# A change to a kernel

A Trainium2 kernel in Tile for eight cores. Each change is traced through the code before it is run; then its result is given, and at the end why.

## The inputs

From the reference program:

~~~python
kernel_name = 'mk_hybrid_d1_jaxref_r8_67a14b'
~~~

The reference program's inputs, by name, type and shape, before any split over the cores:

~~~text
L0_attn_a_x: bfloat16 [2, 2048, 128]
L0_attn_a_norm_w: bfloat16 [128]
L0_attn_a_in_proj_w: bfloat16 [772, 128]
L0_attn_a_conv_w: bfloat16 [256, 4]
L0_attn_a_conv_b: bfloat16 [256]
L0_attn_a_A_log: bfloat16 [4]
L0_attn_a_D: bfloat16 [4]
L0_attn_a_dt_bias: bfloat16 [4]
L0_attn_a_out_proj_w: bfloat16 [128, 256]
L0_attn_b_Wq: bfloat16 [128, 128]
L0_attn_b_Wk: bfloat16 [128, 128]
L0_attn_b_Wv: bfloat16 [128, 128]
L0_attn_b_Wo: bfloat16 [128, 128]
L0_ffn_norm_g: bfloat16 [128]
L0_ffn_norm_b: bfloat16 [128]
L0_ffn_slot_g: bfloat16 [128]
L0_ffn_slot_b: bfloat16 [128]
L0_ffn_scale: bfloat16 [1]
L0_ffn_slot_embeds: bfloat16 [16, 64, 128]
L0_ffn_Wg: bfloat16 [16, 128, 256]
L0_ffn_bg: bfloat16 [16, 256]
L0_ffn_Wu: bfloat16 [16, 128, 256]
L0_ffn_bu: bfloat16 [16, 256]
L0_ffn_Wd: bfloat16 [16, 256, 128]
L0_ffn_bd: bfloat16 [16, 128]
~~~

## The kernel

This version passes the check below.

~~~python
import numpy as np
import ml_dtypes
from concourse import masks, mybir
import concourse.bass as bass
A = mybir.ActivationFunctionType
O = mybir.AluOpType
AX = mybir.AxisListType
BF = mybir.dt.bfloat16
F32 = mybir.dt.float32
ALL8 = [list(range(8))]
EXPSET = "natural_log_exp_and_others"
NEGBIG = -30000.0
def input_shard_spec():
    e8 = ("core_a", "core_b", "hbm")
    return {
        "L0_attn_a_x": ("core_a", ("core_b", "hbm"), None),
        "L0_ffn_slot_embeds": (e8, None, None),
        "L0_ffn_Wg": (e8, None, None),
        "L0_ffn_bg": (e8, None),
        "L0_ffn_Wu": (e8, None, None),
        "L0_ffn_bu": (e8, None),
        "L0_ffn_Wd": (e8, None, None),
        "L0_ffn_bd": (e8, None),
    }
def _consts():
    k = np.arange(128)[:, None]
    t = np.arange(128)[None, :]
    cols = {}
    cols["tri"] = np.concatenate([(k <= t), np.ones((128, 384))], axis=1)
    cols["ntri"] = -1.0 * (k <= t)
    cols["suf"] = (k > t)
    cols["neg"] = NEGBIG * (k > t)
    cols["bmask"] = np.repeat((k // 8) == np.arange(16)[None, :], 9, axis=1)
    cols["tri64"] = ((k % 64) <= np.arange(64)[None, :])
    cols["hm"] = ((k // 8) % 4 == np.arange(4)[None, :])
    off, parts, at = {}, [], 0
    for n, v in cols.items():
        v = np.asarray(v, np.float32)
        off[n] = (at, v.shape[1])
        at += v.shape[1]
        parts.append(v)
    return np.concatenate(parts, axis=1).astype(ml_dtypes.bfloat16), off
def _sels():
    sel = np.zeros((4, 640))
    for i in range(4):
        sel[i, i * 128:(i + 1) * 128] = 1
    sel[0, 512:576] = 1
    sel[1, 576:640] = 1
    return sel.astype(ml_dtypes.bfloat16)
def _table():
    t = np.zeros((8, 36), np.float32)
    for p in range(8):
        q, b = p % 4, p // 4
        if q:
            t[p, p - 1] = 1
        for j in range(4):
            for i in range(4):
                t[p, 8 + j * 4 + i] = 1.0 if j < i < q else 0.0
            t[p, 24 + j] = 0.0 if j < q else NEGBIG
            t[p, 28 + j] = 1.0 if j < q else 0.0
    return t
def kernel(tc, ins, outs):
    nc = tc.nc
    V, S, G, P = nc.vector, nc.scalar, nc.gpsimd, nc.tensor
    out = outs[0]
    I = lambda n: ins["L0_" + n]
    cdata, coff = _consts()
    cdram = nc.inline_tensor(cdata, name="k_consts")
    sdram = nc.inline_tensor(_sels(), name="k_sels")
    tdram = nc.inline_tensor(_table(), name="k_table")
    pid = nc.partition_id()
    bat = pid // 4
    with (
        tc.sbuf_pool(name="sb", bufs=1) as sb,
        tc.manual_schedule(engines={mybir.EngineType.Activation}),
    ):
        pp = None
        cnt = [0]
        nb1 = [8]
        def T(shape, dt=BF, name=None):
            cnt[0] += 1
            return sb.tile(shape, dt, name=name or f"t{cnt[0]}")
        def PS1(shape, dt=F32):
            cnt[0] += 1
            return pp.tile(shape, dt, name=f"p{cnt[0]}", tag="b1", bufs=nb1[0])
        def PS2(shape, dt=F32):
            cnt[0] += 1
            return pp.tile(shape, dt, name=f"p{cnt[0]}", tag="b2", bufs=2)
        def PSA(shape=None):
            cnt[0] += 1
            return pp.tile([128, 512], F32, name=f"p{cnt[0]}", tag="acc", bufs=2)
        def PSL(shape, dt=F32):
            cnt[0] += 1
            return pp.tile(shape, dt, name=f"p{cnt[0]}", tag="L", bufs=4)
        mm = lambda o, l, r, s=True, e=True: P.matmul(o, lhsT=l, rhs=r, start=s, stop=e)
        def gather(dst, src, pattern="R p f -> S p R f", a2a=False):
            with tc.collective(replica_groups=ALL8, shared_outs=[dst], sems=1) as cc:
                kw = {"rearrange": pattern} if a2a else {"repeat": pattern}
                inc = cc.remote_dma_broadcast_einops(dst, src, remote_sem=cc.sems[0], **kw)
                cc.wait_inc(cc.sems[0], inc, acquire=[dst])
        x0 = T([128, 4, 128], BF, "x0")
        nc.sync.dma_start(out=x0[:], in_=I("attn_a_x")[0].rearrange("(p j) d -> p j d", p=128))
        win = T([128, 6, 128], BF, "win")
        nc.sync.dma_start(out=win[:], in_=I("attn_a_in_proj_w")[0:768, :].rearrange("(c p) d -> p c d", p=128))
        cst = T([128, cdata.shape[1]], BF, "cst")
        convw = T([128, 2, 4], BF, "convw")
        nc.sync.dma_start(out=convw[:], in_=I("attn_a_conv_w")[:, :].rearrange("(c p) k -> p c k", p=128))
        vec = T([128, 8], BF, "vec")
        def col(dst, src, q=nc.sync):
            q.dma_start(out=dst, in_=src)
        col(vec[:, 0:1], I("attn_a_norm_w")[:].unsqueeze(1))
        wdt = T([4, 128], BF, "wdt")
        nc.sync.dma_start(out=wdt[:], in_=I("attn_a_in_proj_w")[768:772, :])
        nc.sync.dma_start(out=cst[:], in_=cdram[:, :])
        alog = T([128, 3, 4], BF, "alog")
        col(alog[:, 0, :], I("attn_a_A_log")[:].unsqueeze(0).broadcast_to([128, 4]))
        col(alog[:, 1, :], I("attn_a_dt_bias")[:].unsqueeze(0).broadcast_to([128, 4]))
        S.preload_act_table_set(EXPSET)
        cb = T([128, 4], F32, "cb")
        E1, E2 = 1e-5, 1e-6
        for i, v in enumerate([E1, E1 * E2, E1 * E1, 0.0]):
            G.memset(cb[:, i:i + 1], v)
        idt = T([128, 128], BF, "idt")
        masks.make_identity(nc, idt[:])
        ident = idt[:]
        tbl = T([128, 36], F32, "tbl")
        G.dma_start(out=tbl[:], in_=tdram[bass.ds(pid, 1), :].broadcast_to([128, 36]))
        convb = T([128, 2], BF, "convb")
        col(convb[:], I("attn_a_conv_b")[:].rearrange("(c p) -> p c", p=128), G)
        se = T([128, 128], BF, "se")
        G.dma_start(out=se[:], in_=I("ffn_slot_embeds")[:, :, :].rearrange("e s d -> (e s) d"))
        col(vec[:, 3:4], I("ffn_slot_g")[:].unsqueeze(1), G)
        col(vec[:, 4:5], I("ffn_slot_b")[:].unsqueeze(1), G)
        col(vec[:, 5:6], I("ffn_scale")[:].unsqueeze(0).broadcast_to([128, 1]), G)
        col(alog[:, 2, :], I("attn_a_D")[:].unsqueeze(0).broadcast_to([128, 4]))
        wout = T([128, 256], BF, "wout")
        nc.sync.dma_start(out=wout[:], in_=I("attn_a_out_proj_w")[:, :])
        for i, n in enumerate(["ffn_norm_g", "ffn_norm_b"]):
            col(vec[:, 1 + i:2 + i], I(n)[:].unsqueeze(1))
        sels = T([4, 640], BF, "sels")
        nc.sync.dma_start(out=sels[:], in_=sdram[:, :])
        wg = T([128, 2, 256], BF, "wg")
        wu = T([128, 2, 256], BF, "wu")
        wd = T([128, 2, 2, 128], BF, "wd")
        nc.sync.dma_start(out=wg[:], in_=I("ffn_Wg")[:, :, :].rearrange("e d f -> d e f"))
        nc.sync.dma_start(out=wu[:], in_=I("ffn_Wu")[:, :, :].rearrange("e d f -> d e f"))
        nc.sync.dma_start(out=wd[:], in_=I("ffn_Wd")[:, :, :].rearrange("e (t p) o -> p e t o", p=128))
        bgu = T([4, 2, 128], BF, "bgu")
        nc.sync.dma_start(out=bgu[:, 0, :], in_=I("ffn_bg")[:, :].rearrange("e (t p) -> (e t) p", p=128))
        nc.sync.dma_start(out=bgu[:, 1, :], in_=I("ffn_bu")[:, :].rearrange("e (t p) -> (e t) p", p=128))
        bdr = T([2, 128], BF, "bdr")
        nc.sync.dma_start(out=bdr[:], in_=I("ffn_bd")[:, :])
        wqkvo = T([128, 4, 128], BF, "wqkvo")
        for i, n in enumerate("qkvo"):
            nc.sync.dma_start(out=wqkvo[:, i, :], in_=I("attn_b_W" + n)[:, :])
        K = {n: cst[:, a:a + w] for n, (a, w) in coff.items()}
        def stats_j(st, mv, xt, j):
            V.bn_stats(st[:, j, :], xt[:, j, :])
            V.bn_aggr(mv[:, j, :], st[:, j, :])
        def stats(xt):
            st = T([128, 4, 6], F32)
            mv = T([128, 4, 2], F32)
            for j in range(4):
                stats_j(st, mv, xt, j)
            return mv
        def rsq(var, n, mult, bias):
            ln = T([128, n], F32)
            r = T([128, n], F32)
            S.activation(ln[:], var, A.Ln, bias=bias, scale=mult)
            S.activation(r[:], ln[:], A.Exp, scale=-0.5)
            return r
        ALLE = {mybir.EngineType.DVE, mybir.EngineType.PE}
        nat = lambda ap: ap.rearrange("p (a b) -> p b a", b=4)
        def stats_pair(st, mv, xt, q, mid=lambda: None):
            for j in (2 * q, 2 * q + 1):
                V.bn_stats(st[:, j, :], xt[:, j, :])
                if j % 2 == 0:
                    mid()
            for j in (2 * q, 2 * q + 1):
                V.bn_aggr(mv[:, j, :], st[:, j, :])
        with (
            tc.psum_pool(name="ps1", bufs=1) as pp,
            tc.manual_schedule(engines=ALLE),
        ):
            wT = T([128, 4, 128], BF, "wT")
            wdtT = T([128, 4], BF, "wdtT")
            nwb = T([128, 1], F32, "nwb")
            nw = nwb[:]
            vf = T([128, 8], F32, "vf")
            cwf = T([128, 2, 4], F32, "cwf")
            cvf = T([128, 4], F32, "cvf")
            xnT = T([128, 515], BF, "xnT")
            xnt = xnT[:, 3:515]
            mv0 = stats(x0)
            r2 = rsq(mv0[:, :, 1], 4, 1.0 + E2, cb[:, 1:2])
            pw = PS1([128, 512], BF)
            for i, c in enumerate([0, 1, 4, 5]):
                P.transpose(pw[:, 128 * i:128 * i + 128], win[:, c, :], ident)
            pd = PS1([128, 4], BF)
            P.transpose(pd[:], wdt[:], ident[0:4, 0:4])
            pwm = PS1([128, 512])
            for _ in range(3):
                mm(pwm[:], ident, win[:, 0:4, :].rearrange("p c d -> p (c d)"))
            V.tensor_copy(cwf[:], convw[:])
            V.tensor_copy(nwb[:], vec[:, 0:1])
            nmr = T([128, 4], F32)
            xn = T([128, 4, 128], BF, "xn")
            px = [PS1([128, 4, 128]) for _ in range(2)]
            dg = T([128, 2, 4, 128], BF, "dg")
            wx = T([128, 2, 4, 128], BF, "wx")
            def dgk(c, k):
                V.tensor_scalar(dg[:, c, k, :], ident, cwf[:, c, k:k + 1], None, op0=O.mult)
                mm(px[c][:, k, :], win[:, 2 + c, :], dg[:, c, k, :])
            for k in range(3):
                dgk(0, k)
            V.scalar_tensor_tensor(nmr[:], mv0[:, :, 0], -1.0, r2[:], op0=O.mult, op1=O.mult)
            for j in (0, 2):
                V.tensor_scalar(xn[:, j, :], x0[:, j, :], mv0[:, j, 0:1], r2[:, j:j + 1], op0=O.subtract, op1=O.mult)
            for j in (1, 3):
                S.activation(xn[:, j, :], x0[:, j, :], A.Identity, bias=nmr[:, j:j + 1], scale=r2[:, j:j + 1])
            V.tensor_scalar(wT[:].rearrange("p a b -> p (a b)"), pw[:], nw, None, op0=O.mult)
            V.tensor_scalar(wdtT[:], pd[:], nw, None, op0=O.mult)
            dgk(0, 3)
            pt = PS1([128, 4, 128], BF)
            for j in (0, 2, 1, 3):
                P.transpose(pt[:, j, :], xn[:, j, :], ident)
            for _ in range(2):
                mm(pwm[:], ident, win[:, 0:4, :].rearrange("p c d -> p (c d)"))
            S.activation(wx[:, 0], px[0][:], A.Copy, scale=nw)
            hsend = T([128, 4], BF, "hsend")
            V.tensor_copy(hsend[:], pt[:, :, 127])
            hrec = T([128, 8, 4], BF, "hrec")
            with tc.high_priority():
                gather(hrec[:], hsend[:])
            V.tensor_copy(nat(xnt), pt[:])
            nA = T([128, 4], F32, "nA")
            S.activation(nA[:], alog[:, 0, :], A.Exp)
            r1 = rsq(mv0[:, :, 1], 4, 1.0, cb[:, 0:1])
            st = T([128, 6], F32)
            smv = T([128, 2], F32)
            V.bn_stats(st[:], se[:])
            V.bn_aggr(smv[:], st[:])
            sr = rsq(smv[:, 1:2], 1, 1.0, cb[:, 0:1])
            pdt = PS1([128, 4, 4])
            for j in range(4):
                mm(pdt[:, j, :], xnt[:, 128 * j:128 * j + 128], wdtT[:])
            pbt = PS1([128, 4, 128])
            for j in range(4):
                mm(pbt[:, j, :], xnt[:, 128 * j:128 * j + 128], wT[:, 2, :])
            u = T([128, 4, 4], F32)
            V.tensor_tensor(u[:], pdt[:], alog[:, 1, :].unsqueeze(1).broadcast_to([128, 4, 4]), op=O.add)
            ua = T([128, 4, 4], F32)
            S.activation(ua[:], u[:], A.Abs)
            S.activation(ua[:], ua[:], A.Exp, scale=-1.0)
            S.activation(ua[:], ua[:], A.Ln, bias=1.0)
            for k in range(2):
                dgk(1, k)
            hm1 = T([128, 3, 8], F32)
            V.tensor_tensor(hm1[:], hrec[:, :, 1:4].rearrange("p r f -> p f r"),
                            tbl[:, 0:8].unsqueeze(1).broadcast_to([128, 3, 8]), op=O.mult)
            hm2 = T([128, 3], F32)
            V.tensor_reduce(hm2[:], hm1[:], axis=AX.X, op=O.add)
            V.tensor_copy(xnT[:, 0:3], hm2[:])
            dt = T([128, 4, 4], F32, "dt")
            V.scalar_tensor_tensor(dt[:], u[:], 0.0, ua[:], op0=O.max, op1=O.add)
            a = T([128, 4, 4], BF, "a")
            V.scalar_tensor_tensor(a[:], dt[:], -1.0, nA[:].unsqueeze(1).broadcast_to([128, 4, 4]), op0=O.mult, op1=O.mult)
            abig = T([128, 16, 64], BF, "abig")
            G.tensor_copy(abig[:], a[:].rearrange("p j h -> p (j h)").unsqueeze(2).broadcast_to([128, 16, 64]))
            al = lambda j, c: abig[:, 4 * j + 2 * c:4 * j + 2 * c + 2, :].rearrange("p h d -> p (h d)")
            pxc = [PS1([128, 512]) for _ in range(2)]
            def conv(c):
                for k in (3, 2, 1, 0):
                    mm(pxc[c][:], wx[:, c, k, :], xnT[:, k:k + 512], k == 3, k == 0)
            conv(0)
            ones = K["tri"][:, 128:256]
            tri = K["tri"][:, 0:128]
            pW = PS1([128, 4, 4, 4])
            mm(pW[:], K["suf"], a[:].unsqueeze(2).broadcast_to([128, 4, 4, 4]), True, False)
            for m in range(1, 4):
                mm(pW[:, 0:m, m:4, :], ones, a[:, m, :].unsqueeze(1).unsqueeze(1).broadcast_to([128, m, 4 - m, 4]), False, m == 3)
            pT = PS1([128, 4])
            for j in range(4):
                mm(pT[:], ones, a[:, j, :], j == 0, j == 3)
            W = T([128, 4, 4, 4], F32, "W")
            S.activation(W[:], pW[:], A.Exp)
            for k in range(2, 4):
                dgk(1, k)
            V.tensor_scalar(wx[:, 1].rearrange("p k d -> p (k d)"), px[1][:].rearrange("p k d -> p (k d)"), nw, None, op0=O.mult)
            conv(1)
            V.tensor_copy(cvf[:, 0:2], convb[:])
            for hh in range(2):
                V.tensor_copy(cvf[64 * hh:64 * hh + 64, 2:4], alog[64 * hh:64 * hh + 64, 2, hh::2])
            rp = T([128, 4], F32)
            nm = T([128, 4], F32)
            V.tensor_scalar(rp[:], r1[:], 1.0, None, op0=O.add)
            V.scalar_tensor_tensor(nm[:], mv0[:, :, 0], -1.0, r1[:], op0=O.mult, op1=O.mult)
            xres = T([128, 4, 128], F32, "xres")
            for j in range(4):
                G.tensor_scalar(xres[:, j, :], x0[:, j, :], rp[:, j:j + 1], nm[:, j:j + 1], op0=O.mult, op1=O.add)
            Btok = T([128, 4, 128], BF, "Btok")
            V.tensor_copy(Btok[:], pbt[:])
            WD = T([128, 4, 4], F32, "WD")
            V.tensor_tensor(WD[:], W[:, :, 3, :], dt[:], op=O.mult)
            pb = PS1([128, 512])
            mm(pb[:], wT[:, 2, :], xnt)
            pc = PS1([128, 512])
            mm(pc[:], wT[:, 3, :], xnt)
            BT = T([128, 512], BF, "BT")
            CT = T([128, 512], BF, "CT")
            pz = [PS1([128, 512]) for _ in range(2)]
            for c in range(2):
                mm(pz[c][:], wT[:, c, :], xnt)
            spf = T([128, 132], F32, "spl")
            V.tensor_copy(spf[:, 128:132], pT[:])
            dD = T([128, 2, 128], BF, "dD")
            for c in range(2):
                V.tensor_scalar(dD[:, c, :], ident, cvf[:, 2 + c:3 + c], None, op0=O.mult)
            xcT = T([128, 2, 512], BF, "xcT")
            zs = T([128, 2, 512], BF, "zs")
            for c in range(2):
                S.activation(xcT[:, c, :], pxc[c][:], A.Silu, bias=cvf[:, c:c + 1])
            S.copy(CT[:], pc[:])
            for c in range(2):
                S.activation(zs[:, c, :], pz[c][:], A.Silu)
            S.preload_act_table_set(EXPSET)
            V.tensor_copy(vf[:, 1:6], vec[:, 1:6])
            seh = T([128, 128], BF)
            V.tensor_scalar(seh[:], se[:], smv[:, 0:1], sr[:], op0=O.subtract, op1=O.mult)
            sgb = T([128, 2], F32)
            V.scalar_tensor_tensor(sgb[:], vf[:, 3:5], -1.0, vf[:, 5:6].broadcast_to([128, 2]), op0=O.mult, op1=O.mult)
            pse = PS1([128, 128], BF)
            P.transpose(pse[:], seh[:], ident)
            seT1 = T([128, 128], BF, "seT1")
            V.tensor_scalar(seT1[:], pse[:], sgb[:, 0:1], sgb[:, 1:2], op0=O.mult, op1=O.add)
            seT = T([128, 8, 128], BF, "seT")
            gather(seT[:], seT1[:])
            V.tensor_copy(BT[:], pb[:])
            pxt = PS1([128, 4, 2, 128], BF)
            for c in range(2):
                for j in range(4):
                    P.transpose(pxt[:, j, c, :], xcT[:, c, 128 * j:128 * j + 128], ident)
            pG = PS1([128, 4, 128])
            pLs = {}
            def decay(j):
                pLs[j] = PS1([128, 4, 128])
                mm(pLs[j][:], K["ntri"], a[:, j, :].unsqueeze(2).broadcast_to([128, 4, 128]), True, False)
                mm(pLs[j][:], ident, K["neg"].unsqueeze(1).broadcast_to([128, 4, 128]), False, False)
                for h in range(4):
                    mm(pLs[j][:, h, :], a[:, j, h:h + 1].broadcast_to([128, 128]), tri, False, h == 3)
            for j in range(4):
                mm(pG[:, j, :], BT[:, 128 * j:128 * j + 128], CT[:, 128 * j:128 * j + 128])
            decay(0)
            pxv = pxt[:].rearrange("p j c (g d) -> p (j c g) d", g=2)
            dxe = T([128, 4, 4, 64], BF, "dxe")
            dtx = T([128, 4, 4, 64], BF, "dtx")
            pS = PS1([128, 256])
            for q in range(2):
                V.tensor_tensor(dxe[:, 2 * q:2 * q + 2].rearrange("p j h d -> p (j h) d"), pxv[:, 8 * q:8 * q + 8],
                                WD[:, 2 * q:2 * q + 2].rearrange("p j h -> p (j h)").unsqueeze(2).broadcast_to([128, 8, 64]), op=O.mult)
                for j in (2 * q, 2 * q + 1):
                    mm(pS[:], Btok[:, j, :], dxe[:, j].rearrange("p h d -> p (h d)"), j == 0, j == 3)
            Es = {0: T([128, 4, 128], BF)}
            S.activation(Es[0][:], pLs[0][:], A.Exp)
            S.copy(spf[:].bitcast(BF)[:, 0:256], pS[:])
            srf = T([128, 8, 132], F32, "srec")
            with tc.high_priority():
                gather(srf[:], spf[:])
            decay(1)
            W2 = T([128, 4, 4, 4], F32, "W2")
            srec = srf[:].bitcast(BF)
            V.tensor_tensor(dtx[:].rearrange("p j h d -> p (j h) d"), pxv,
                            dt[:].rearrange("p j h -> p (j h)").unsqueeze(2).broadcast_to([128, 16, 64]), op=O.mult)
            Gs = T([128, 4, 128], BF, "Gs")
            V.tensor_copy(Gs[:], pG[:])
            M = T([128, 4, 4, 128], BF, "M")
            Es[1] = T([128, 4, 128], BF)
            S.activation(Es[1][:], pLs[1][:], A.Exp)
            S.copy(W2[:], W[:])
            dxl = [T([128, j, 4, 64], BF, f"dxl{j}") for j in range(1, 4)]
            for j in range(1, 4):
                G.tensor_tensor(dxl[j - 1][:], dtx[:, 0:j], W2[:, 0:j, j - 1, :].unsqueeze(3).broadcast_to([128, j, 4, 64]), op=O.mult)
            for j in range(4):
                if j > 1:
                    Es[j] = T([128, 4, 128], BF)
                    S.activation(Es[j][:], pLs[j][:], A.Exp)
                V.tensor_tensor(M[:, j], Es[j][:], Gs[:, j, :].unsqueeze(1).broadcast_to([128, 4, 128]), op=O.mult)
                if j < 2:
                    decay(j + 2)
            Rz = T([128, 2, 512], BF, "Rz")
            Rc = T([128, 2, 512], BF, "Rc")
            for c in range(2):
                pR = PS1([128, 512])
                for j in range(4):
                    mm(pR[:, 128 * j:128 * j + 128], al(j, c), tri)
                S.activation(Rz[:, c, :], pR[:], A.Exp)
            Tl = srec[:, bass.ds(bat * 4, 4), 256:264].bitcast(F32)
            wm = T([128, 3, 4, 4], F32)
            V.tensor_tensor(wm[:], Tl.rearrange("p i h -> p h i").unsqueeze(1).broadcast_to([128, 3, 4, 4]),
                            tbl[:, 8:20].rearrange("p (j i) -> p j i", i=4).unsqueeze(2).broadcast_to([128, 3, 4, 4]), op=O.mult)
            wsum = T([128, 3, 4], F32)
            V.tensor_reduce(wsum[:], wm[:], axis=AX.X, op=O.add)
            V.tensor_tensor(wsum[:], wsum[:], tbl[:, 24:27].unsqueeze(2).broadcast_to([128, 3, 4]), op=O.add)
            wx3 = T([128, 3, 4], F32)
            S.activation(wx3[:], wsum[:], A.Exp)
            py = [PS1([128, 512]) for _ in range(2)]
            for c in range(2):
                mm(py[c][:], dD[:, c, :], xcT[:, c, :], True, False)
            for j in range(4):
                for h in range(4):
                    mm(py[h // 2][64 * (h % 2):64 * (h % 2) + 64, 128 * j:128 * j + 128], dtx[:, j, h, :], M[:, j, h, :], False, j == 3)
            for c in range(2):
                pR2 = PS1([128, 512])
                for j in range(4):
                    mm(pR2[:, 128 * j:512], al(j, c), K["tri"][:, 0:512 - 128 * j], j == 0, j == 3)
                S.activation(Rc[:, c, :], pR2[:], A.Exp)
            for c in range(2):
                G.tensor_tensor(Rc[:, c, :], Rc[:, c, :], zs[:, c, :], op=O.mult)
            V.tensor_tensor(Rz[:], Rz[:], zs[:], op=O.mult)
            hw = T([128, 3, 4, 64], BF)
            V.tensor_tensor(hw[:], srec[:, bass.ds(bat * 4, 3), 0:256].rearrange("p j (h d) -> p j h d", h=4),
                            wx3[:].unsqueeze(3).broadcast_to([128, 3, 4, 64]), op=O.mult)
            hin = T([128, 256], BF, "hin")
            hwf = hw[:].rearrange("p j h d -> p j (h d)")
            V.tensor_tensor(hin[:], hwf[:, 0, :], hwf[:, 1, :], op=O.add)
            V.tensor_tensor(hin[:], hin[:], hwf[:, 2, :], op=O.add)
            Hl = T([128, 3, 256], BF, "Hl")
            for q, js in enumerate(((1, 2), (3,))):
                pH = PS1([128, len(js), 256])
                for j in js:
                    for jj in range(j):
                        mm(pH[:, j - js[0], :], Btok[:, jj, :], dxl[j - 1][:, jj].rearrange("p h d -> p (h d)"), jj == 0, jj == j - 1)
                S.copy(Hl[:, js[0] - 1:js[-1], :], pH[:])
            po = PS1([128, 2, 128], BF)
            for c in range(2):
                P.transpose(po[:, c, :], wout[:, 128 * c:128 * c + 128], ident)
            woT = T([128, 2, 128], BF, "woT")
            S.copy(woT[:], po[:])
            ya = T([128, 2, 512], BF, "ya")
            yb = T([128, 2, 512], BF, "yb")
            yc = T([128, 2, 512], BF, "yc")
            G.memset(yb[:, :, 0:128], 0.0)
            for c in range(2):
                V.tensor_tensor(ya[:, c, :], py[c][:], zs[:, c, :], op=O.mult)
            for c in range(2):
                pyc = PS1([128, 512])
                mm(pyc[:], hin[:, 128 * c:128 * c + 128], CT[:])
                V.tensor_tensor(yc[:, c, :], pyc[:], Rc[:, c, :], op=O.mult)
            for c in range(2):
                pyl = PS1([128, 512])
                for j in range(1, 4):
                    mm(pyl[:, 128 * j:128 * j + 128], Hl[:, j - 1, 128 * c:128 * c + 128], CT[:, 128 * j:128 * j + 128])
                V.tensor_tensor(yb[:, c, 128:512], pyl[:, 128:512], Rz[:, c, 128:512], op=O.mult)
            va = T([128, 4, 16, 9], BF, "va")
            kvp = T([128, 4, 144], BF, "kvp")
            G.memset(va[:, :, :, 8:9], 1.0)
            G.memset(kvp[:, 0, :], 0.0)
            hmf = T([128, 4], F32)
            G.tensor_copy(hmf[:], K["hm"])
            pq = PS1([128, 4, 128], BF)
            for i in range(4):
                P.transpose(pq[:, i, :], wqkvo[:, i, :], ident)
            laT = T([128, 4, 128], BF, "laT")
            S.copy(laT[:], pq[:])
            lrow = T([128, 8], F32, "lrow")
            S.copy(lrow[:], tbl[:, 28:36])
            lmask = T([128, 3, 128], BF, "lmask")
            for r_ in range(3):
                G.tensor_scalar(lmask[:, r_, :], ident, lrow[:, r_:r_ + 1], None, op0=O.mult)
            pO = [PS1([128, 128]) for _ in range(4)]
            str4 = lambda t_, c, j: nat(t_[:, c, :])[:, j, :]
            for i, (s_, c) in enumerate((s_, c) for s_ in (ya, yc) for c in range(2)):
                for j in range(4):
                    mm(pO[j][:], str4(s_, c, j), woT[:, c, :], i == 0, False)
            x1 = T([128, 4, 128], F32, "x1")
            st1 = T([128, 4, 6], F32)
            mv1 = T([128, 4, 2], F32)
            def x1_out(q):
                for j in (2 * q, 2 * q + 1):
                    for c in range(2):
                        mm(pO[j][:], str4(yb, c, j), woT[:, c, :], False, c == 1)
                for j in (2 * q, 2 * q + 1):
                    V.tensor_tensor(x1[:, j, :], pO[j][:], xres[:, j, :], op=O.add)
                stats_pair(st1, mv1, x1, q)
            x1_out(0)
            x1_out(1)
            for _ in range(4):
                mm(PS1([128, 512])[:], ident, cst[:, 0:512])
        tri64 = K["tri64"]
        zrow = kvp[0:1, 0, 0:128]
        def warm(n, alloc=None):
            for _ in range(n):
                p = (alloc or PSA)([128, 512])
                mm(p[:], ident, cst[:, 0:512])
        def ln_pairs(xin, mv, emit_x, mult, bias, tag, half, nwarm, wide=True):
            xh = T([128, 4, 129], BF, tag + "xh")
            if wide:
                G.memset(xh[:, :, 128:129], 1.0)
            nmr = T([128, 4], F32)
            ln = T([128, 4], F32)
            r = T([128, 4], F32)
            pt = [PS1([128, 2, 128], BF) for _ in range(2)]
            sl = [slice(0, 2), slice(2, 4)]
            def rsq2(q):
                S.activation(ln[:, sl[q]], mv[:, sl[q], 1], A.Ln, bias=bias, scale=mult)
                S.activation(r[:, sl[q]], ln[:, sl[q]], A.Exp, scale=-0.5)
            def scale_act():
                V.scalar_tensor_tensor(nmr[:, 1:2], mv[:, 1:2, 0], -1.0, r[:, 1:2], op0=O.mult, op1=O.mult)
                S.activation(xh[:, 1, 0:128], xin[:, 1, :], A.Identity, bias=nmr[:, 1:2], scale=r[:, 1:2])
            def scale_dve(j):
                V.tensor_scalar(xh[:, j, 0:128], xin[:, j, :], mv[:, j, 0:1], r[:, j:j + 1], op0=O.subtract, op1=O.mult)
            emit_x(0)
            rsq2(0)
            emit_x(1, scale_act)
            rsq2(1)
            scale_dve(0)
            warm(nwarm)
            for j in (0, 1):
                P.transpose(pt[j // 2][:, j % 2, :], xh[:, j, 0:128], ident)
            evac, use = half(pt)
            evac(0)
            warm(1)
            for j in (2, 3):
                scale_dve(j)
                P.transpose(pt[j // 2][:, j % 2, :], xh[:, j, 0:128], ident)
            evac(1)
            for q in range(2):
                use(q)
            return xh
        def ffn(xin, mv, emit_x, tag, last=False):
            xaT = T([128, 512], BF, tag + "xaT")
            Ls, Pms, pTs, PTs, pDs = {}, {}, {}, {}, {}
            def half(pt):
                def evac_(q):
                    o, i_ = xaT[:, 256 * q:256 * q + 256], pt[q][:].rearrange("p b a -> p (b a)")
                    if q:
                        V.tensor_scalar(o, i_, vf[:, 1:2], vf[:, 2:3], op0=O.mult, op1=O.add)
                    else:
                        S.activation(o, i_, A.Identity, scale=vf[:, 1:2], bias=vf[:, 2:3])
                def use(q):
                    for t in range(4):
                        if not q:
                            Ls[t] = PSL([128, 512])
                        mm(Ls[t][:, 256 * q:256 * q + 256], seT[:, t, :], xaT[:, 256 * q:256 * q + 256])
                return evac_, use
            xh = ln_pairs(xin, mv, emit_x, 1.0 + E1, cb[:, 2:3], tag, half, 5 if last else 4)
            snf = T([128, 8, 66], F32, tag + "snd")
            snd = snf[:].bitcast(BF)
            seF = seT[:].rearrange("p a b -> p (a b)")
            def logit(t):
                Ls[t] = PSL([128, 512])
                mm(Ls[t][:], seT[:, t, :], xaT[:])
            def copyPT(t):
                PTs[t] = sb.tile([128, 4, 128], BF, name=f"PT{tag}{t}", tag="PT", bufs=3)
                V.tensor_copy(PTs[t][:], pTs[t][:])
            def disp(t):
                q, i = t // 2, t % 2
                if i == 0:
                    pDs[q] = PSA()[:, 0:258].rearrange("p (i f) -> p i f", i=2)
                for j in range(4):
                    mm(pDs[q][:, i, :], PTs[t][:, j, :], xh[:, j, :], j == 0, j == 3)
            def evac(q):
                e = S.copy
                e(snd[:, 2 * q:2 * q + 2, 0:128], pDs[q][:, :, 0:128])
                e(snf[:, 2 * q:2 * q + 2, 64:65], pDs[q][:, :, 128:129])
            den = T([128, 4], F32)
            ngh = T([128, 4, 2], F32)
            ng = T([128, 4], F32)
            dnh = T([128, 4, 2], F32)
            CTk = T([128, 8, 4, 128], BF, tag + "CTk")
            pL, Cm, pC = {}, {}, {}
            def c_logit(j):
                for i in range(2):
                    c_half(j, i)
            def c_half(j, i):
                pL[j, i] = PSL([128, 512])
                mm(pL[j, i][:], xaT[:, 128 * j:128 * j + 128], seF[:, 512 * i:512 * i + 512])
            def c_maxh(j, i, e=V):
                e.tensor_reduce(ngh[:, j, i:i + 1], pL[j, i][:], axis=AX.X, op=O.min)
            def c_max(j, e=V):
                c_maxh(j, 0, e)
                c_maxh(j, 1, e)
                c_ng(j, e)
            def c_ng(j, e=V):
                e.tensor_tensor(ng[:, j:j + 1], ngh[:, j, 0:1], ngh[:, j, 1:2], op=O.min)
            def c_exp(j, *hs):
                if j not in Cm:
                    Cm[j] = sb.tile([128, 8, 128], BF, name=f"Cm{tag}{j}", tag="Cm", bufs=2)
                for i in hs or (0, 1):
                    S.activation(Cm[j][:, 4 * i:4 * i + 4, :].rearrange("p a b -> p (a b)"), pL[j, i][:], A.Exp, bias=ng[:, j:j + 1],
                                 scale=-1.0, accum_out=dnh[:, j, i:i + 1])
            def c_tr(j):
                pC[j] = PS1([128, 8, 128], BF)
                for t in range(8):
                    P.transpose(pC[j][:, t, :], Cm[j][:, t, :], ident)
            def c_out(j, e):
                (S.copy if e is S else e.tensor_copy)(CTk[:, :, j, :], pC[j][:])
            for s in range(10):
                if s < 8:
                    V.tensor_reduce(snf[:, s, 65:66], Ls[s][:], axis=AX.X, op=O.min)
                    Pms[s] = sb.tile([128, 512], BF, name=f"Pm{tag}{s}", tag="Pm", bufs=3)
                    S.activation(Pms[s][:], Ls[s][:], A.Exp, bias=snf[:, s, 65:66], scale=-1.0)
                if s >= 4 and s % 2 == 0:
                    evac(s // 2 - 2)
                if s >= 2:
                    copyPT(s - 2)
                    disp(s - 2)
                if s + 4 < 8:
                    logit(s + 4)
                elif s in (6, 8):
                    c_half(0, s // 2 - 3)
                if s < 8:
                    pTs[s] = PS1([128, 4, 128], BF)
                    for j in range(4):
                        P.transpose(pTs[s][:, j, :], Pms[s][:, 128 * j:128 * j + 128], ident)
            for i in range(2):
                c_maxh(0, i)
            c_ng(0)
            evac(3)
            c_logit(1)
            c_exp(0)
            rf = T([128, 8, 66], F32, tag + "rcv")
            gather(rf[:], snf[:], "R p S f -> S p R f", True)
            rcv = rf[:].bitcast(BF)
            c_max(1)
            c_exp(1, 0)
            warm(2)
            c_logit(2)
            c_maxh(2, 0)
            c_tr(0)
            warm(4)
            nM = T([128, 2], F32)
            nmv = rf[:, :, 65].rearrange("p (b r) -> p b r", b=2)
            V.tensor_reduce(nM[:], nmv, axis=AX.X, op=O.min)
            w = T([128, 2, 4], F32)
            V.tensor_tensor(w[:], nM[:].unsqueeze(2).broadcast_to([128, 2, 4]), nmv, op=O.subtract)
            S.activation(w[:], w[:], A.Exp)
            c_exp(1, 1)
            c_maxh(2, 1)
            c_ng(2)
            c_exp(2)
            S.preload_act_table_set("gelu_and_others")
            c_tr(1)
            warm(3)
            ws = T([128, 2, 4], F32)
            V.tensor_tensor(ws[:], w[:], rf[:, :, 64].rearrange("p (b r) -> p b r", b=2), op=O.mult)
            dn = T([128, 2], F32)
            V.tensor_reduce(dn[:], ws[:], axis=AX.X, op=O.add)
            V.reciprocal(dn[:], dn[:])
            wn = T([128, 2, 4], F32)
            V.tensor_tensor(wn[:], w[:], dn[:].unsqueeze(2).broadcast_to([128, 2, 4]), op=O.mult)
            rw = T([128, 2, 4, 128], BF, tag + "rw")
            pSl = [PSA()[:, 0:128], PSL([128, 512])[:, 0:128]]
            for b in range(2):
                for r_ in range(4):
                    (G if b and r_ == 3 else V).tensor_scalar(rw[:, b, r_, :], ident, wn[:, b, r_:r_ + 1], None, op0=O.mult)
                    mm(pSl[b], rcv[:, 4 * b + r_, 0:128], rw[:, b, r_, :], r_ == 0, r_ == 3)
            sT = T([128, 2, 2, 64], BF, tag + "sT")
            pg = PSA()[:].rearrange("p (a b) -> p a b", a=4)
            pu = PSL([128, 512])[:].rearrange("p (a b) -> p a b", a=4)
            c_half(3, 0)
            mm(pg, bgu[:, 0, :], sels[0:4, 0:512], True, False)
            mm(pu, bgu[:, 1, :], sels[0:4, 0:512], True, False)
            for b in range(2):
                o, i_ = sT[:, :, b, :], pSl[b].rearrange("p (e s) -> p e s", e=2)
                V.tensor_scalar(o, i_, vf[:, 1:2], vf[:, 2:3], op0=O.mult, op1=O.add)
            for p_, w_ in ((pg, wg), (pu, wu)):
                for e in range(2):
                    for f in range(2):
                        mm(p_[:, 2 * e + f, :], w_[:, e, 128 * f:128 * f + 128], sT[:, e].rearrange("p b s -> p (b s)"), False, e + f == 2)
            ga = T([128, 4, 128], BF, tag + "ga")
            hh = T([128, 4, 128], BF, tag + "hh")
            pe = [PSA()[:, 0:128], PSL([128, 512])[:, 0:128]]
            for b in range(2):
                mm(pe[b], sels[0:2, 512:640], bdr[:], True, False)
            warm(2, PS1)
            rden = T([128, 4], F32)
            def c_den(s):
                V.tensor_tensor(den[:, s], dnh[:, s, 0], dnh[:, s, 1], op=O.add)
                V.reciprocal(rden[:, s], den[:, s])
            c_out(0, V)
            c_out(1, V)
            for e in range(2):
                sl = slice(2 * e, 2 * e + 2)
                S.activation(ga[:, sl, :], pg[:, sl, :], A.Gelu)
                V.tensor_tensor(hh[:, sl, :], ga[:, sl, :], pu[:, sl, :], op=O.mult)
                for b in range(2):
                    for f in range(2):
                        mm(pe[b][64 * e:64 * e + 64, :], hh[:, 2 * e + f, 64 * b:64 * b + 64], wd[:, e, f, :], False, f == 1)
            eo = T([128, 2, 4, 128], BF, tag + "eo")
            V.tensor_copy(eo[:, 0], pe[0].unsqueeze(1).broadcast_to([128, 4, 128]))
            S.preload_act_table_set(EXPSET)
            S.copy(eo[:, 1], pe[1].unsqueeze(1).broadcast_to([128, 4, 128]))
            ea = T([128, 8, 128], BF, tag + "ea")
            gather(ea[:], eo[:].rearrange("p b r d -> p (b r) d"), "R p S f -> S p R f", True)
            c_half(3, 1)
            c_max(3)
            c_tr(2)
            warm(4)
            c_exp(3)
            c_out(2, V)
            c_den(slice(0, 3))
            xo = T([128, 4, 128], BF if last else F32, tag + "xo")
            st = T([128, 4, 6], F32)
            mvo = T([128, 4, 2], F32)
            pX = {}
            def out_x(q, mid=None):
                for j in (2 * q, 2 * q + 1):
                    pX[j] = PSL([128, 128])
                    for t in range(8):
                        mm(pX[j][:], CTk[:, t, j, :], ea[:, t, :], t == 0, t == 7)
                if q == 0:
                    c_tr(3)
                else:
                    c_den(slice(3, 4))
                for j in (2 * q, 2 * q + 1):
                    V.scalar_tensor_tensor(xo[:, j, :], pX[j][:], rden[:, j:j + 1], xin[:, j, :], op0=O.mult, op1=O.add)
                    if j == 1:
                        c_out(3, V)
                if last:
                    return xo
                else:
                    stats_pair(st, mvo, xo, q, mid or (lambda: None))
            return xo, mvo, out_x
        fin = [T([128, 8, 256], BF, f"fin{q}") for q in range(2)]
        ov = out.rearrange("b t d -> (b t d)").rearrange("(r p j d) -> p r (j d)", r=8, p=128, j=4)
        def finish(out_x):
            with tc.collective(replica_groups=ALL8, shared_outs=[f[:] for f in fin], sems=2) as cc:
                inc = []
                for q in range(2):
                    xo = out_x(q)
                    inc.append(cc.remote_dma_broadcast_einops(
                        fin[q][:], xo[:, 2 * q:2 * q + 2, :].rearrange("p a b -> p (a b)"), remote_sem=cc.sems[q], repeat="R p f -> S p R f"))
                for q in range(2):
                    cc.wait_inc(cc.sems[q], inc[q], acquire=[fin[q][:]])
            for q in range(2):
                for h, q_ in enumerate((nc.sync, nc.scalar)):
                    q_.dma_start(out=ov[:, 4 * h:4 * h + 4, 256 * q:256 * q + 256], in_=fin[q][:, 4 * h:4 * h + 4, :])
        def linattn(xin, mv, emit_x):
            xT = T([128, 512], BF, "laxT")
            def half(pt):
                def evac_(q):
                    (V.tensor_copy if q else S.copy)(nat(xT[:])[:, 2 * q:2 * q + 2], pt[q][:])
                return evac_, lambda q: None
            ln_pairs(xin, mv, emit_x, 1.0, cb[:, 0:1], "la", half, 5, False)
            pf, ex, rl, ft = {}, {}, {}, {}
            for i in (1, 0):
                pf[i] = PSL([128, 512])
                mm(pf[i][:], laT[:, i, :], xT[:])
            pv = PS1([128, 4, 128])
            for j in range(4):
                mm(pv[:, j, :], xT[:, 128 * j:128 * j + 128], laT[:, 2, :])
            pN = [PSA() for _ in range(2)]
            no = lambda j: pN[j // 2][:, 144 * (j % 2):144 * (j % 2) + 144]
            for i in range(2):
                mm(pN[i][:, 0:288], zrow, cst[0:1, 0:288], True, False)
            for i in (1, 0):
                rl[i] = T([128, 512], F32)
                ex[i] = T([128, 512], BF)
                if i:
                    S.activation(rl[i][:], pf[i][:], A.Relu, scale=-1.0)
                    S.activation(ex[i][:], rl[i][:], A.Exp, scale=-1.0)
                else:
                    V.tensor_scalar(rl[i][:], pf[i][:], 0.0, None, op0=O.min)
                    S.activation(ex[i][:], rl[i][:], A.Exp)
                ft[i] = T([128, 512], BF)
            kT, qT = ft[1], ft[0]
            warm(2, PSL)
            V.tensor_copy(va[:, :, :, 0:8], pv[:].rearrange("p j (h e) -> p j h e", h=16))
            V.scalar_tensor_tensor(kT[:], pf[1][:], 0.0, ex[1][:], op0=O.max, op1=O.add)
            vaf = va[:].rearrange("p j h e -> p j (h e)")
            pk = PS1([128, 512], BF)
            for j in range(4):
                P.transpose(pk[:, 128 * j:128 * j + 128], kT[:, 128 * j:128 * j + 128], ident)
            ktok = T([128, 4, 128], BF, "ktok")
            S.copy(ktok[:].rearrange("p a b -> p (a b)"), pk[:])
            V.scalar_tensor_tensor(qT[:], pf[0][:], 0.0, ex[0][:], op0=O.max, op1=O.add)
            bm = K["bmask"]
            pKV = PS1([128, 144])
            for j in range(4):
                mm(pKV[:], ktok[:, j, :], vaf[:, j, :], j == 0, j == 3)
            qe = T([128, 4, 512], BF, "qe")
            for hh in range(3):
                V.tensor_scalar(qe[:, hh, :], qT[:], hmf[:, hh:hh + 1], None, op0=O.mult)
            S.activation(qe[:, 3, :], qT[:], A.Copy, scale=hmf[:, 3:4])
            kvs = T([128, 144], BF, "kvs")
            V.tensor_tensor(kvs[:], pKV[:], bm, op=O.mult)
            kvr = T([128, 8, 144], BF, "kvr")
            gather(kvr[:], kvs[:])
            At = [T([128, 4, 2, 4, 64], BF, f"At{j}") for j in range(2)]
            tri8 = tri64.unsqueeze(1).broadcast_to([128, 8, 64])
            pAs = {}
            def intra_a(q):
                pA = [PSL([128, 2, 4, 64]) for _ in range(4)]
                pAs[q] = pA
                for b_ in range(2):
                    for c in range(2):
                        lo = 128 * (2 * q + b_) + 64 * c
                        for g in range(4):
                            mm(pA[g][64 * c:64 * c + 64, b_], kT[32 * g:32 * g + 32, lo:lo + 64], qe[32 * g:32 * g + 32, :, lo:lo + 64])
            def intra_m(q, between):
                pa = [p_[:].rearrange("p b h t -> p (b h) t") for p_ in pAs[q]]
                ag = [At[q][:, g].rearrange("p b h t -> p (b h) t") for g in range(4)]
                for g in (1, 2, 3):
                    S.copy(ag[g], pa[g])
                G.tensor_tensor(ag[1], ag[1], tri8, op=O.mult)
                V.tensor_tensor(ag[0], pa[0], tri8, op=O.mult)
                between()
                for g in (2, 3):
                    V.tensor_tensor(ag[g], ag[g], tri8, op=O.mult)
            def intra_b(j):
                for h in range(16):
                    for c in range(2):
                        s = slice(64 * c, 64 * c + 64)
                        mm(no(j)[s, 9 * h:9 * h + 9], At[j // 2][s, h // 4, j % 2, h % 4, :], va[s, j, h, :], False, False)
            def inter(j):
                mm(no(j), qT[:, 128 * j:128 * j + 128], kvp[:, j, :], False, False)
            def inter_half(j):
                mm(no(j)[64:128, :], qT[:, 128 * j + 64:128 * j + 128], kvh[:, j, :], False, False)
            def inter_core(j):
                mm(no(j), qT[:, 128 * j:128 * j + 128], kvb[:], False, j % 2 == 1)
            pP = PS1([128, 3, 144])
            pH = [None, None]
            kvh = T([128, 4, 144], BF, "kvh")
            def half(i):
                pH[i] = PS1([128, 2, 144])
                for b in range(2):
                    mm(pH[i][:, b, :], ktok[0:64, 2 * i + b, :], vaf[0:64, 2 * i + b, :])
            def half_mask(i):
                V.tensor_tensor(kvh[:, 2 * i:2 * i + 2, :], pH[i][:], bm.unsqueeze(1).broadcast_to([128, 2, 144]), op=O.mult)
            intra_a(0)
            for j in range(1, 4):
                for jj in range(j):
                    mm(pP[:, j - 1, :], ktok[:, jj, :], vaf[:, jj, :], jj == 0, jj == j - 1)
            half(0)
            intra_m(0, lambda: V.tensor_tensor(kvp[:, 1:4, :], pP[:], bm.unsqueeze(1).broadcast_to([128, 3, 144]), op=O.mult))
            half_mask(0)
            for j in (1, 2, 3):
                inter(j)
            intra_a(1)
            half(1)
            intra_m(1, lambda: half_mask(1))
            intra_b(0)
            intra_b(1)
            pB = PS1([128, 144])
            for r_ in range(3):
                mm(pB[:], lmask[:, r_, :], kvr[:, bass.ds(bat * 4 + r_, 1), :].rearrange("p a b -> p (a b)"), r_ == 0, r_ == 2)
            kvb = T([128, 144], BF, "kvb")
            S.copy(kvb[:], pB[:])
            for j in (0, 1):
                inter_half(j)
            for j in (0, 1):
                inter_core(j)
            for j in (2, 3):
                intra_b(j)
            for j in (2, 3):
                inter_half(j)
                inter_core(j)
            rd = T([128, 4, 16], F32)
            ot = T([128, 4, 128], BF, "ot")
            oT = T([128, 512], BF, "oT")
            for a_ in range(2):
                nv = pN[a_][:, 0:288].rearrange("p (b h e) -> p b h e", b=2, h=16)
                sl = slice(2 * a_, 2 * a_ + 2)
                V.tensor_scalar(rd[:, sl, :], nv[:, :, :, 8], 1e-8, None, op0=O.add)
                V.reciprocal(rd[:, sl, :], rd[:, sl, :])
                pt2 = PS1([128, 256], BF)
                for b_ in range(2):
                    j = 2 * a_ + b_
                    V.tensor_tensor(ot[:, j, :].rearrange("p (h e) -> p h e", h=16), nv[:, b_, :, 0:8],
                                    rd[:, j, :].unsqueeze(2).broadcast_to([128, 16, 8]), op=O.mult)
                    P.transpose(pt2[:, 128 * b_:128 * b_ + 128], ot[:, j, :], ident)
                S.copy(oT[:, 256 * a_:256 * a_ + 256], pt2[:])
            x3 = T([128, 4, 128], F32, "x3")
            st = T([128, 4, 6], F32)
            mvo = T([128, 4, 2], F32)
            def out_x(q, mid=None):
                for j in (2 * q, 2 * q + 1):
                    pY = PSL([128, 128])
                    mm(pY[:], nat(oT[:])[:, j, :], laT[:, 3, :])
                    V.tensor_tensor(x3[:, j, :], pY[:], xin[:, j, :], op=O.add)
                stats_pair(st, mvo, x3, q, mid or (lambda: None))
            return x3, mvo, out_x
        nb1[0] = 2
        with (
            tc.psum_pool(name="ps2", bufs=1) as pp,
            tc.manual_schedule(engines=ALLE),
        ):
            y = ffn(x1, mv1, lambda q, mid=None: mid and mid(), "f1")
            y = linattn(*y)
            _, _, fo = ffn(*y, "f2", last=True)
            finish(fo)
~~~

## The check

Each version is built for the chip and then run in the instruction-level simulator with its race detector on. The run must end, and the outputs must be finite and agree with the reference within bounds. A version can fail by a data race, a semaphore race, a deadlock, NaN or inf, wrong values, a read of memory that it has not written, or a refusal by the build. The simulator fills memory that was never written with NaN and refuses most reads of bytes that still belong to an earlier tile. Tile gives a tile its slot at its first write; tiles of one tag take their slots in the order in which the code first writes them, while other ready work may be reordered; a deadlock over slots is found when the kernel is built. The race detector takes semaphore waits and drains, with what follows from them, as order. Queue order serves between TensorE's matmuls and transposes, except in the row-tile case below; on another engine it does not order a compute instruction's write after an earlier compute instruction's read, whatever the distance. It also counts as data races, when nothing orders them, two engines on one PSUM bank and 32-partition quadrant, reads included; two matmuls from different row tiles of one tiling mode into one bank and quadrant; and two Pool instructions in which different Q7 cores both read or both write the same 16 partitions, the cores being counted from each operand's start partition. A wait on an engine's compute instruction covers its earlier compute instructions. Most reads of SBUF or PSUM bytes last written under another tensor's name are refused, padding included.

## Change 1, to the kernel above

~~~diff
--- before.py
+++ after.py
@@ -566,6 +566,7 @@
             den = T([128, 4], F32)
             ngh = T([128, 4, 2], F32)
             ng = T([128, 4], F32)
+            ng0 = T([128, 2], F32)
             dnh = T([128, 4, 2], F32)
             CTk = T([128, 8, 4, 128], BF, tag + "CTk")
             pL, Cm, pC = {}, {}, {}
@@ -604,6 +605,8 @@
                     evac(s // 2 - 2)
                 if s >= 2:
                     copyPT(s - 2)
+                    if s in (7, 8):
+                        V.tensor_reduce(ng0[:, s - 7:s - 6], pL[0, 0][:, 256 * s - 1792:256 * s - 1536], axis=AX.X, op=O.min)
                     disp(s - 2)
                 if s + 4 < 8:
                     logit(s + 4)
@@ -613,8 +616,8 @@
                     pTs[s] = PS1([128, 4, 128], BF)
                     for j in range(4):
                         P.transpose(pTs[s][:, j, :], Pms[s][:, 128 * j:128 * j + 128], ident)
-            for i in range(2):
-                c_maxh(0, i)
+            c_maxh(0, 1)
+            V.tensor_tensor(ngh[:, 0, 0:1], ng0[:, 0:1], ng0[:, 1:2], op=O.min)
             c_ng(0)
             evac(3)
             c_logit(1)
@@ -626,7 +629,7 @@
             c_exp(1, 0)
             warm(2)
             c_logit(2)
-            c_maxh(2, 0)
+            c_max(2)
             c_tr(0)
             warm(4)
             nM = T([128, 2], F32)
@@ -636,8 +639,6 @@
             V.tensor_tensor(w[:], nM[:].unsqueeze(2).broadcast_to([128, 2, 4]), nmv, op=O.subtract)
             S.activation(w[:], w[:], A.Exp)
             c_exp(1, 1)
-            c_maxh(2, 1)
-            c_ng(2)
             c_exp(2)
             S.preload_act_table_set("gelu_and_others")
             c_tr(1)
@@ -673,7 +674,7 @@
             pe = [PSA()[:, 0:128], PSL([128, 512])[:, 0:128]]
             for b in range(2):
                 mm(pe[b], sels[0:2, 512:640], bdr[:], True, False)
-            warm(2, PS1)
+            warm(1, PS1)
             rden = T([128, 4], F32)
             def c_den(s):
                 V.tensor_tensor(den[:, s], dnh[:, s, 0], dnh[:, s, 1], op=O.add)
@@ -687,6 +688,7 @@
                 for b in range(2):
                     for f in range(2):
                         mm(pe[b][64 * e:64 * e + 64, :], hh[:, 2 * e + f, 64 * b:64 * b + 64], wd[:, e, f, :], False, f == 1)
+            c_maxh(3, 0)
             eo = T([128, 2, 4, 128], BF, tag + "eo")
             V.tensor_copy(eo[:, 0], pe[0].unsqueeze(1).broadcast_to([128, 4, 128]))
             S.preload_act_table_set(EXPSET)
@@ -694,7 +696,8 @@
             ea = T([128, 8, 128], BF, tag + "ea")
             gather(ea[:], eo[:].rearrange("p b r d -> p (b r) d"), "R p S f -> S p R f", True)
             c_half(3, 1)
-            c_max(3)
+            c_maxh(3, 1)
+            c_ng(3)
             c_tr(2)
             warm(4)
             c_exp(3)
@@ -851,35 +854,44 @@
                 inter_half(j)
             for j in (0, 1):
                 inter_core(j)
-            for j in (2, 3):
-                intra_b(j)
-            for j in (2, 3):
-                inter_half(j)
-                inter_core(j)
             rd = T([128, 4, 16], F32)
             ot = T([128, 4, 128], BF, "ot")
             oT = T([128, 512], BF, "oT")
-            for a_ in range(2):
+            x3 = T([128, 4, 128], F32, "x3")
+            st = T([128, 4, 6], F32)
+            mvo = T([128, 4, 2], F32)
+            pt2 = {}
+            def normalize(a_):
                 nv = pN[a_][:, 0:288].rearrange("p (b h e) -> p b h e", b=2, h=16)
                 sl = slice(2 * a_, 2 * a_ + 2)
                 V.tensor_scalar(rd[:, sl, :], nv[:, :, :, 8], 1e-8, None, op0=O.add)
                 V.reciprocal(rd[:, sl, :], rd[:, sl, :])
-                pt2 = PS1([128, 256], BF)
                 for b_ in range(2):
                     j = 2 * a_ + b_
                     V.tensor_tensor(ot[:, j, :].rearrange("p (h e) -> p h e", h=16), nv[:, b_, :, 0:8],
                                     rd[:, j, :].unsqueeze(2).broadcast_to([128, 16, 8]), op=O.mult)
-                    P.transpose(pt2[:, 128 * b_:128 * b_ + 128], ot[:, j, :], ident)
-                S.copy(oT[:, 256 * a_:256 * a_ + 256], pt2[:])
-            x3 = T([128, 4, 128], F32, "x3")
-            st = T([128, 4, 6], F32)
-            mvo = T([128, 4, 2], F32)
-            def out_x(q, mid=None):
-                for j in (2 * q, 2 * q + 1):
+            def turn(a_):
+                pt2[a_] = PS1([128, 256], BF)
+                for b_ in range(2):
+                    P.transpose(pt2[a_][:, 128 * b_:128 * b_ + 128], ot[:, 2 * a_ + b_, :], ident)
+                S.copy(oT[:, 256 * a_:256 * a_ + 256], pt2[a_][:])
+            def project(a_, mid=lambda: None):
+                for j in (2 * a_, 2 * a_ + 1):
                     pY = PSL([128, 128])
                     mm(pY[:], nat(oT[:])[:, j, :], laT[:, 3, :])
                     V.tensor_tensor(x3[:, j, :], pY[:], xin[:, j, :], op=O.add)
-                stats_pair(st, mvo, x3, q, mid or (lambda: None))
+                stats_pair(st, mvo, x3, a_, mid)
+            normalize(0)
+            intra_b(2)
+            turn(0)
+            intra_b(3)
+            for j in (2, 3):
+                inter_half(j)
+                inter_core(j)
+            normalize(1)
+            turn(1)
+            def out_x(q, mid=None):
+                project(q, mid or (lambda: None))
             return x3, mvo, out_x
         nb1[0] = 2
         with (
~~~

### Trace

1. Hunks in order.
- h1: new SBUF tile `ng0` [128, 2] F32 per `ffn` call.
- h2: at s = 7 and s = 8, a DVE min over one half of `pL[0, 0]` (tag "L") into a column of `ng0`.
- h3: `c_maxh(0, 0)` is replaced by a `tensor_tensor` min of the two `ng0` columns into `ngh[:, 0, 0:1]`.
- h4, h5: `c_maxh(2, 0)` becomes `c_max(2)`; the later `c_maxh(2, 1)` and `c_ng(2)` go.
- h6: `warm(2, PS1)` becomes `warm(1, PS1)` (tag "b1", two slots).
- h7, h8: `c_max(3)` is split, with `c_maxh(3, 0)` moved ahead of the `eo` copies.
- h9: the `linattn` tail is reordered into `normalize`, `turn` and `project`; it touches `pN`, `pt2`, `ot`, `oT`, `x3`.

2. h2 indices. Does `pL[0, 0]` exist at s = 7? `elif s in (6, 8): c_half(0, s // 2 - 3)` gives `c_half(0, 0)` at s = 6 and `c_half(0, 1)` at s = 8. At s = 7 the slice is 1792-1792 = 0 to 1792-1536 = 256, into column 0. At s = 8 it is 256 to 512, into column 1. The two slices cover all 512 columns once, and the matmul of s = 6 wrote all 512. At s = 9 the condition is false. Both `ng0` columns are therefore written before h3 reads them.

3. h2 operands. A DVE reduce from one F32 PSUM tensor to [128, 1] in SBUF is an allowed read. The h3 instruction has two SBUF inputs, both from `ng0` at partition 0, so the two-quadrant hazard on VectorE does not arise. The Trainium skill warns that adjacent DVE instructions do not make a read-after-write safe by themselves. Here `ng0`, `ngh` and `ng` are ordinary tiles outside any critical section, so the dependency tracking supplies the waits. Min over two halves is exactly the min over the whole, so `ng[:, 0:1]` keeps its value.

4. h2 slots and order. DVE, PE and Activation all keep written order, so a cycle would need a first write that waits on a release which itself waits behind it. "L" has four slots. `Ls[0..3]` are followed by `Ls[4..7]` at s = 0..3. `pL[0, 0]` at s = 6 takes a slot of `Ls[4]` or `Ls[5]`, whose readers are at s = 4 and 5. At s = 7 DVE does the `Ls[7]` reduce, `copyPT(5)`, then the new reduce. That one waits for the PE matmul of s = 6, which sits after `disp(4)`, and `disp(4)` needs only `copyPT(4)`, already earlier on DVE. `disp(5)` follows the new reduce only in program order; it waits for `copyPT(5)`, which is ahead. At s = 8 `pL[0, 1]` is a different tile, live together with `pL[0, 0]` (held until `c_exp(0)`), and therefore in a different bank from the one being reduced. No cycle and no bank overlap.

5. h3 followed by `c_logit(1)`. Live "L" tiles are then (0,0), (0,1), (1,0), (1,1): four. `c_exp(0)` on Activation releases the first two, after `c_ng(0)`, which depends on nothing later. This closes.

6. h4. Does `c_max(2)` on DVE now block something PE needs to produce (2,1)? `c_logit(2)` is written before it. It needs two slots, released by `c_exp(0)`; (1,0) is released by `c_exp(1, 0)`. `c_exp(0)` needs only `ng` column 0, and `c_exp(1, 0)` needs column 1 from `c_max(1)`, which precedes. The `warm(2)` in front uses "acc", whose earlier holders `pDs[2]` and `pDs[3]` are read by `evac(2)` and `evac(3)` on Activation before `c_exp(0)`. So `c_max(2)` finishes without help from later DVE work.

7. h5. The removed lines were the only writers of `ngh[:, 2, 1:2]` and `ng[:, 2:3]`. `c_max` calls `c_maxh(j, 0)`, `c_maxh(j, 1)` and `c_ng(j)`, so both are written before `c_exp(2)` takes `bias=ng[:, j:j + 1]`. Tiles (2,0) and (2,1) stay live until `c_exp(2)` as before. Closed.

8. h6. "b1" has two slots, held by `pC[0]` and `pC[1]` at that point, while `c_out(0, V)` and `c_out(1, V)` are written after the warm. The PE warm matmul waits for `c_out(0)`. On DVE, what lies ahead of `c_out(0)` is the `rw` and `sT` work, fed by PE instructions ahead of the warm. `c_out(0)` itself needs only `c_tr(0)`. So the wait ends. One warm takes one released slot; `c_tr(2)` can use that of `pC[1]`, and `c_tr(3)` whatever has drained. One tile fewer removes no result, since warm outputs are never read.

9. h7 and h8. `c_half(3, 0)` is written before `pg` is used, so (3,0) has been written before `c_maxh(3, 0)`. Its slot: first writes run `pSl[1]`, (3,0), `pu`, `pe[1]`, four tiles, in slots that `c_exp(1, 0)`, `c_exp(1, 1)` and `c_exp(2)` release. (3,0) is held until `c_exp(3)` either way. `c_half(3, 1)` takes the slot of `pSl[1]`, released by the `sT` writes, or of `pu` or `pe[1]`, whose readers are ahead of it. Then `c_maxh(3, 1)` and `c_ng(3)` complete the same three instructions before `c_exp(3)`. `c_maxh(3, 0)` sits between the `hh` products and the `eo` copy on DVE, and needs neither. Closed.

10. h9, early read of `pN[0]`. Is any write to `pN[0]` still to come after `normalize(0)`? `no(j)` maps j = 0, 1 to `pN[0]` and j = 2, 3 to `pN[1]`. Writers of `pN[0]` are the `zrow` matmul, `inter(1)`, `intra_b(0)`, `intra_b(1)`, `inter_half(0)`, `inter_half(1)`, `inter_core(0)` and `inter_core(1)`. All stand before `normalize(0)`, and the last has stop = (1 % 2 == 1). `inter(2)`, `inter(3)` and everything after write `pN[1]`. So the sums are complete.

11. h9, banks. While DVE reads `pN[0]` in `normalize(0)`, PE runs `intra_b(2)` into `pN[1]`. Each "acc" tile is [128, 512] F32, a full 2 KiB bank, so the pair is on separate banks, which the Trainium skill's PSUM page states runs clean. `turn(0)` writes `pt2[0]`, a "b1" bank. Moving it between `intra_b(2)` and `intra_b(3)` leaves the matmul order inside `pN[1]` unchanged: `intra_b(2)`, `intra_b(3)`, then half and core for 2 and 3. No new row-tile pair meets in that bank.

12. h9, slots and waits. `pt2[0]` needs a "b1" slot; `pP`, `pH[0]`, `pH[1]` and `pB` are read by `intra_m`, `half_mask` and the `kvb` copy, all written earlier. PE at `turn(0)` waits for `ot` blocks 0 and 1 from DVE, and `normalize(0)` depends on PE only up to `inter_core(1)`. `turn(1)` can take the other slot. No cycle.

13. h9, data. `normalize(a_)` writes `rd[:, sl, :]` and `ot` for j = 2a_, 2a_+1; `turn(a_)` transposes those same blocks into columns 256a_ to 256a_+256 of `oT`. `project` reads `nat(oT[:])[:, j, :]`, a stride-4 read over all 512 columns, so it needs both turns. Is it called too early? Only `out_x` calls it, and `out_x` runs from the next `ffn`'s `emit_x`, after `linattn` returned and hence after `turn(1)`. `mid` passes through to `stats_pair`, with a default lambda when None. `x3`, `st` and `mvo` are only declared earlier; their first writes remain in `project`.

14. Weighing. Every added read has an earlier writer, the removed reductions are covered by `c_max(2)` and the `ng0` pair, and slot waits all end. The riskiest new access is the read of `pN[0]` while PE continues; it is closed by `no = lambda j: pN[j // 2]...` together with `inter_core(1)` standing before `normalize(0)`. The forecast is a pass.

Verdict before the run: it passes the check (chance of passing: 94 in 100).

### Result

The version passed the check.

## Why change 1 passed

A near version read memory that it had not written, or went out of bounds:

~~~text
concourse.bass_interp.WorkerFailure: Worker process crashed during simulation: 1 (exit code 1), 3 (exit code 1), 4 (exit code 1), 5 (exit code 1), 6 (exit code 1), 7 (exit code 1)
Worker 1 raised RuntimeError: Attempt to read data for sbuf tensor oT_1295 (id: 178) accessed memory that's partially uninitialized
(The other workers' errors are in this exception's `raised`, and on stderr.)
~~~

From that version to this one:

~~~diff
--- before.py
+++ after.py
@@ -886,5 +886,4 @@
             turn(0)
             intra_b(3)
-            project(0)
             for j in (2, 3):
                 inter_half(j)
@@ -893,6 +892,5 @@
             turn(1)
             def out_x(q, mid=None):
-                if q:
-                    project(1, mid or (lambda: None))
+                project(q, mid or (lambda: None))
             return x3, mvo, out_x
         nb1[0] = 2
~~~

The change could most easily have broken where `linattn`'s output projection reads `oT`. `turn(a_)` fills only `oT[:, 256 * a_:256 * a_ + 256]`, but `project` feeds the matmul `nat(oT[:])[:, j, :]`. `nat` is `"p (a b) -> p b a"` with b=4, so each j reads columns j, j+4, … across all 512, and 64 of its 128 columns lie in the half that `turn(1)` writes. In this version `project` is called only by `out_x`, which the next `ffn` runs through `emit_x` after `linattn` has returned, hence after `turn(1)`. Both halves are written by then.

The near version called `project(0)` right after `intra_b(3)`, ahead of `turn(1)`. PE keeps written order, so its matmuls read `oT` with columns 256 to 511 still unwritten. The message says so: a read of "sbuf tensor oT_1295" that is "partially uninitialized". The differing lines are that call and, in `out_x`, the `if q:` and the call of `project` under it. The deciding rule, that a plain matmul such as this one may not read memory never written, comes from the check and the message; the stride comes from the code.

The other early read, `normalize(0)` on `pN[0]`, holds because every write to `pN[0]`, up to `inter_core(1)`, is written before it, and what PE writes while DVE reads it goes to `pN[1]` and `pt2[0]`, which are other banks.

On a chip. No chip run of this version is shown, and a pass in the simulator leaves that open.

The trace in hindsight. The forecast was right. Step 13 decided it: it saw the stride-4 read over all 512 columns and the need for both turns. Step 14 ranked `pN[0]` as riskiest, while the near version broke at `oT`.

Step 9's list of first writes in "L", `pSl[1]`, `c_half(3, 0)`, `pu`, `pe[1]`, matches the code. Step 10 is false in "`inter(2)`, `inter(3)` and everything after write `pN[1]`": `intra_b(0)`, `intra_b(1)`, `inter_half` and `inter_core` for 0 and 1 come after `inter(3)` and write `pN[0]`, as the step's own list says, and `turn(0)` writes `pt2[0]`. Its conclusion stands, because all of the `pN[0]` writers are ahead of `normalize(0)`. Step 4 is false in "`disp(4)` needs only `copyPT(4)`": it first writes `pDs[2]`, so it also needs an "acc" slot, which `evac(0)` on Activation frees at s = 4; that is earlier work, so no cycle follows.

The pass settles the slot doubts of steps 4, 6, 8 and 12 for the build.

To carry over. When work on one half of a tile is moved earlier, expand the consumer's access pattern: a strided view such as `nat(oT[:])[:, j, :]` can need both halves even for the first output, so its call must follow the last write.
